# A change to a kernel

A Trainium2 kernel in raw Bass. Each change is traced through the code before it is run; then its result is given, and at the end why.

## The inputs

From the reference program:

~~~python
kernel_name = 'mk_adj_ffn_d2_adj_r2_dc3b48'
~~~

The reference program's inputs, by name, type and shape:

~~~text
x: float32 [32, 256, 128]
adj: float32 [32, 256, 256]
L0_gnn_W_rel: float32 [128, 128]
L0_gnn_b_rel: float32 [128]
L0_gnn_W_root: float32 [128, 128]
L0_gnn_ln_gamma: float32 [128]
L0_gnn_ln_beta: float32 [128]
L0_ffn_Wr: float32 [128, 8]
L0_ffn_br: float32 [8]
L0_ffn_W1: float32 [8, 128, 256]
L0_ffn_b1: float32 [8, 256]
L0_ffn_W2: float32 [8, 256, 128]
L0_ffn_b2: float32 [8, 128]
L0_ffn_gamma: float32 [128]
L0_ffn_beta: float32 [128]
L1_gnn_W_t: float32 [128, 128]
L1_gnn_b_t: float32 [128]
L1_gnn_W_h: float32 [128, 128]
L1_gnn_theta: float32 [128, 128]
L1_ffn_router_w: float32 [8, 128]
L1_ffn_w1: float32 [8, 341, 128]
L1_ffn_w2: float32 [8, 128, 341]
L1_ffn_w3: float32 [8, 341, 128]
~~~

## The kernel

This version passes the check below. Parts that the changes do not touch are left out, as marked.

~~~python
import concourse.bass as bass
from concourse import mybir
from contextlib import ExitStack
P = 128
UNROLL = 4
PEEL = 12
LN_EPS = 1e-5
DEG_EPS = 1e-6
def pipeline(eng, count, lag, step, peel=PEEL, until=None, later=None, start=0):
    whole = count // UNROLL
    for n in range(start, peel):
        step(n, n % UNROLL)
    for first, end, do in ((peel, whole * UNROLL, step),) if until is None else ((peel, until, step), (until, whole * UNROLL, later)):
        with eng.Fori(first // UNROLL, end // UNROLL) as g:
            for u in range(UNROLL):
                do(g * UNROLL + u, u)
    for n in range(whole * UNROLL, count + lag):
        do(n, n % UNROLL)
# ... lines 19 to 22 left out
def live(n, lag, count):
    return not isinstance(n, int) or 0 <= n - lag < count
def reused(eng, done, m, depth, per=1):
    if not isinstance(m, int) or m >= depth:
        eng.wait_ge(done, (m - depth + 1) * per)
def build(nc, x, adj, W_rel, b_rel, W_root, g_gamma, g_beta, Wr, br, W1, b1, W2, b2, f_gamma, f_beta,
# ... lines 29 to 33 left out
    B, S, D = x.shape
    T = S // P
    NT = B * T
    E, _, F = W1.shape
    FC = F // P
    K = 2
    H = w1.shape[1]
    HC = -(-H // P)
    HL = H - (HC - 1) * P
    BLOCKS = 2
    NTB = NT // BLOCKS
    NGB = NTB * K + E
    NG = BLOCKS * NGB
    ROW = D + 4
# ... lines 48 to 50 left out
    with ctx:
        def sb(name, shape, dt=F32):
            return ctx.enter_context(nc.sbuf_tensor(name, shape, dt))
        def pb(name, shape):
            return ctx.enter_context(nc.psum_tensor(name, shape, F32))
        def sem(name):
            return ctx.enter_context(nc.semaphore(name))
        def dram(name, shape, dt=F32):
# ... lines 59 to 71 stand in the diff
        cols = sb("cols", [D, NROW])
        Wg = sb("Wg", [D, 2, D])
        cen = sb("cen", [P, P])
        mixT = sb("mixT", [P, P])
# ... lines 76 to 81 stand in the diff
        br_b = sb("br_b", [P, E])
        b2_sb = sb("b2_sb", [E, D])
        fgam = sb("fgam", [P, D])
        fbet = sb("fbet", [P, D])
# ... lines 86 to 101 left out
        Wc = sb("Wc", [D, 3, D])
        bt_row = sb("bt_row", [1, D])
        norm = sb("norm", [P, NT])
# ... lines 105 to 112 stand in the diff
        etab_f = sb("etab_f", [1, NG + 8])
        gidx = sb("gidx", [P, NGB])
        tok_id = sb("tok_id", [P, NT])
# ... lines 116 to 122 stand in the diff
        W1b = sb("W1b", [P, 4, K, F])
        W2b = sb("W2b", [P, 4, K, FC, D])
        gT = sb("gT", [P, 2, K, FC, S])
        xb = sb("xb", [P, 4, T, D])
        yb = sb("yb", [P, 4, T, D])
        xbeta = sb("xbeta", [P, 4, T, D])
        AJ = sb("AJ", [P, 4, T, S])
        AT = sb("AT", [P, 4, T, S])
        mv = sb("mv", [P, 4, T, 2])
        st = sb("st", [P, 2, T, 6])
        nm = sb("nm", [P, 4, T])
# ... lines 134 to 146 stand in the diff
        hrel = sb("hrel", [P, 2, T, D + 1])
        mv1 = sb("mv1", [P, 2, T, 2])
        st1 = sb("st1", [P, 2, T, 6])
        q1 = sb("q1", [P, 2, T])
        xp = sb("xp", [P, 2, T, D])
        PS = pb("PS", [P, 8, 512])
        ps = [PS[:, i] for i in range(8)]
# ... lines 154 to 158 left out
        b2flat = b2b[:].rearrange("p b c -> p (b c)")
        w2flat = W2b[:].rearrange("p a k c d -> p (a k c d)")
# ... lines 161 to 172 left out
        mn = wflat[:, 1024:1536].rearrange("p (a t c) -> p a t c", a=2, t=T)
        ee = wflat[:, 1536:2048].rearrange("p (a t c) -> p a t c", a=2, t=T)
# ... lines 175 to 205 stand in the diff
        def tokens(t, m):
            return t[:, bass.ds(m * T, T), :]
        def tile(t, m):
            return t[:, bass.ds(m, 1), :].rearrange("p o c -> p (o c)")
        s_id = sem("s_id"); s_ones = sem("s_ones"); s_row = sem("s_row"); s_wg = sem("s_wg"); s_colp = sem("s_colp"); s_col = sem("s_col"); s_cen = sem("s_cen"); s_mix = sem("s_mix"); s_wgp = sem("s_wgp"); s_wgm = sem("s_wgm")
        x_in = [sem(f"x_in{i}") for i in range(4)]
# ... lines 212 to 218 stand in the diff
        s_cst = sem("s_cst"); rlink = sem("rlink"); route0_ps = sem("route0_ps"); route0_in = sem("route0_in"); r_sub = sem("r_sub"); r_exp = sem("r_exp")
        r_b2 = sem("r_b2"); r_b2w = sem("r_b2w"); r_b2d = sem("r_b2d"); r_b2b = sem("r_b2b"); r_eidx = sem("r_eidx")
        w_in = [sem(f"w_in{i}") for i in range(4)]
        f_h = sem("f_h"); f_g = sem("f_g"); f_y = sem("f_y"); f_xn = sem("f_xn"); f_xb = sem("f_xb"); f_xbeta = sem("f_xbeta")
        f_sum = sem("f_sum"); f_st = sem("f_st"); f_q = sem("f_q"); f_pow = sem("f_pow"); f_n = sem("f_n"); f_gm = sem("f_gm"); x2_rdy = sem("x2_rdy")
        s_wc = sem("s_wc"); c_deg = sem("c_deg"); c_norm = sem("c_norm")
        ws_in = sem("ws_in")
        wp_ps = sem("wp_ps"); wp_sb = sem("wp_sb")
# ... lines 227 to 237 stand in the diff
        o_in = [sem(f"o_in{i}") for i in range(4)]; o_b = sem("o_b"); o_out = [sem(f"o_out{i}") for i in range(4)]
        z_in = sem("z_in"); z_b = sem("z_b"); z_out = sem("z_out")
# ... lines 240 to 244 left out
        L_Y, L_SUM, L_N, L_X2 = 1, 2, 4, 5
# ... lines 246 to 252 stand in the diff
        N_XT, N_H, N_MUL, N_HT, N_Y, N_SC = 1, 2, 3, 4, 5, 6
        def tiles_beside(n):
            j = 2 * (n - ROUTE)
            return range(j, j + 2 if n < B + LAG4 - 1 else NTB)
        @block.sync
        def _(sp):
# ... lines 259 to 261 left out
            def load_raw(e):
                for i, w in enumerate((w1, w3)):
                    raw = w13_raw[e][:, i * HC * P:(i + 1) * HC * P].rearrange("p (c d) -> p c d", c=HC)
                    sp.dma_start(raw[:, 0:HC - 1], w[e, 0:(HC - 1) * P].rearrange("(c p) d -> p c d", p=P)).then_inc(ws_in, 16)
                    sp.dma_start(raw[0:HL, HC - 1], w[e, (HC - 1) * P:H]).then_inc(ws_in, 16)
                sp.dma_start(w2_raw[e], w2[e]).then_inc(ws_in, 16)
            def load(n, u):
                if live(n, 0, B):
                    reused(sp, q_rdy, n, 4, per=3)
                    sp.dma_start(tokens(X, n), x[bass.ds(n, 1)].rearrange("o (p t) c -> p (o t) c", p=P)).then_inc(x_in[u], 16)
# ... lines 272 to 320 left out
            def load_adjT(n, u):
                if isinstance(n, int) and n == 4:
                    sp.wait_ge(pad_out, 4)
                if isinstance(n, int) and n >= 4:
                    part = slots_dram[(n - 4) * (NG // 8) * P:(n - 3) * (NG // 8) * P]
                    sp.dma_start(part.rearrange("(g p) c -> p g c", p=P), pad_row[:].unsqueeze(1).to_broadcast([P, NG // 8, ROW])).then_inc(d_pad, 16)
                reused(sp, c_hom, n, 4)
                sp.dma_start(AT[:, u].rearrange("p t i -> p (t i)"), adjT_dram[bass.ds(n, 1)].rearrange("o p f -> p (o f)")).then_inc(at_in[u], 16)
            pipeline(sp, B, 0, load_adjT)
            for u in range(4):
                sp.wait_ge(d_sc[u], 16 * K * (NTB // 4))
            def load_slots(n, u):
                reused(sp, e_gate, n, 4, per=2)
                reused(sp, e_xt, n, 4)
                sp.dma_start(XS[:, u], slots_dram[bass.ds(n * P, P)]).then_inc(e_in[u], 16)
            pipeline(sp, NGB, 0, load_slots, peel=4)
            for i in range(2):
                sp.wait_ge(d_sc[i], 16 * K * (NTB // 4 + NTB // 2))
            for_more(sp, NGB, GIVEN, load_slots)
            for u in range(4):
                sp.wait_ge(e_sc[u], 16 * (NGB // 4))
            def store_sum(j):
                sp.wait_ge(z_b, j * 2 + 2)
                sp.dma_start(out[bass.ds(j, 1)].rearrange("b (p t) c -> p (b t) c", p=P), z_sum.rearrange("p (t c) -> p t c", c=D)).then_inc(z_out, 16)
            def load_slots_and_y(n, u):
                load_slots(n, u)
                if u == 1:
# ... lines 348 to 350 left out
                    for k, ybuf in enumerate((z_y1, z_y2)):
                        sp.dma_start(ybuf.rearrange("p (t c) -> p t c", c=D), y_dram[bass.ds(j * T * P + k * NT * P, T * P)].rearrange("(p t) c -> p t c", p=P)).then_inc(z_in, 16)
# ... lines 353 to 358 left out
            sp.wait_ge(z_out, 16 * (NTB // 2))
# ... lines 360 to 367 left out
        def _(gp):
# ... lines 369 to 389 left out
            def step(n, u):
                if live(n, 0, B):
# ... lines 392 to 396 left out
                    gp.tensor_tensor(ab[:, u, 1], q[:, u, 0], nm[:, u], ALU.mult).then_inc(ab_a, 1)
                m = n - L_XX
                if live(n, L_XX, B):
                    v = (u - L_XX) % 4
                    gp.wait_ge(ab_a, m + 1)
# ... lines 402 to 404 left out
                    last.then_inc(xx_rdy, 1)
                m = n - L_X1
                if live(n, L_X1, B):
                    gp.wait_ge(q1_rdy, (m + 1) * 2)
                    gp.tensor_tensor(rstd1[:, bass.ds(m * T, T)], q1[:, (u - L_X1) % 2], half[:, 0:T], ALU.pow).then_inc(pow1, 1)
                    gp.wait_ge(pow1, m + 1)
                    gp.tensor_tensor(bias1[:, bass.ds(m * T, T)], rstd1[:, bass.ds(m * T, T)], nm1[:, (u - L_X1) % 2], ALU.mult).then_inc(nb1, 1)
            for n in range(B + LAG1):
                step(n, n % UNROLL)
            gp.wait_ge(c_deg, 1)
            gp.tensor_tensor(norm[:], norm[:], half[:], ALU.pow).then_inc(c_norm, 1)
# ... lines 416 to 421 stand in the diff
                        gp.wait_ge(r_b2b, n * 4 + 16)
                    gp.wait_ge(f_xn, n + 1)
                    gp.tensor_tensor(xb[:, u], xb[:, u], b2b[:, bass.ds(n, 1), :].to_broadcast([P, T, D]), ALU.add).then_inc(f_xb, 1)
                m = n - L_SUM
                if live(n, L_SUM, B):
                    reused(gp, x2_rdy, m, 4)
                    gp.tensor_tensor(xbeta[:, (u - L_SUM) % 4], tokens(X, m), fbet[:].unsqueeze(1).to_broadcast([P, T, D]), ALU.add).then_inc(f_xbeta, 1)
                    gp.wait_ge(f_q, (m + 1) * 2)
                    v = (u - L_SUM) % 4
                    gp.tensor_tensor(q[:, v, 0], q[:, v, 0], half[:, 0:T], ALU.pow).then_inc(f_pow, 1)
# ... lines 432 to 455 stand in the diff
            pipeline(gp, ROUTE, 0, gnn1, peel=16, start=LAG3)
            gp.wait_ge(d_pad, 8 * 16)
# ... lines 458 to 464 stand in the diff
                    v = (u - N_SC) % 4
                    gp.wait_ge(e_ys, m + 1)
                    gp.indirect_dma_start(y_dram, bass.IndirectOffsetOnAxis(ap=scatter_i[:, m:m + 1].bitcast(mybir.dt.uint32), axis=0),
                                          YS[:, v], None, bounds_check=K * NT * P - 1, oob_is_err=False).then_inc(e_sc[v], 16)
# ... lines 469 to 475 stand in the diff
        def _(act):
            act.wait_ge(s_colp, 1)
            act.activation(cols[:], ps_z[0][:, 0:NROW], ACT.Copy).then_inc(s_col, 1)
            act.wait_ge(s_col, 1)
            act.activation(bet_D[:], cols[:, 1:2], ACT.Copy, scale=1.0 / D).then_inc(s_col, 1)
            act.wait_ge(s_col, 2)
            act.wait_ge(s_cen, 1)
            act.activation(mixT[:], cen[:], ACT.Identity, scale=cols[:, 0:1], bias=bet_D[:]).then_inc(s_mix, 1)
            act.wait_ge(s_wgp, 1)
            act.activation(Wg[:].rearrange("p a c -> p (a c)"), ps_z[1][:, 0:2 * D], ACT.Copy).then_inc(s_wgm, 1)
            def step(n, u):
                m = n - L_XPT
                if live(n, L_XPT, B):
                    act.wait_ge(xp_ps, m + 1)
                    act.activation(X0T[:, bass.ds(m * S, S)], ps_xp[:, 0:S], ACT.Identity, accum_out=tok_sum[:, bass.ds(m, 1)]).then_inc(xp_sb, 1)
# ... lines 491 to 541 left out
            act.activation(b2w[:], ps[0][0:B, 0:D], ACT.Copy).then_inc(r_b2w, 1)
            act.wait_ge(route0_in, IN_DONE)
            def ffn0(n, u):
                m = n - L_N
                if live(n, L_N, B):
                    v = (u - L_N) % 4
                    act.wait_ge(f_nb, m + 1)
                    for t in range(T):
# ... lines 550 to 555 stand in the diff
                    last.then_inc(f_xn, 1)
                    reused(act, f_y, n, 2)
                    for k in range(K):
                        act.wait_ge(f_h, n * K + k + 1)
                        for c in range(FC):
# ... lines 561 to 573 stand in the diff
                act.activation(R_all[1][:, of_block], R_all[0][:, of_block], ACT.Exp).then_inc(q_exp, 1)
            def gnn1(n, u):
                m = n - M_X3
                if live(n, M_X3, B):
                    act.wait_ge(c_mn, m + 1)
                    reused(act, x3_rdy, m, 2)
                    act.activation(ee[:, (u - M_X3) % 2], mn[:, (u - M_X3) % 2], ACT.Exp).then_inc(c_exp, 1)
                m = n - M_PR
                if live(n, M_PR, B):
                    v = (u - M_PR) % 4
                    pp = PS[:, 2 + 2 * (v % 2):4 + 2 * (v % 2)]
                    act.wait_ge(c_p, m + 1)
                    reused(act, c_hom, m, 2)
                    reused(act, c_o, m, 4, per=3)
                    for t in range(T):
                        last = act.activation(hrel[:, v % 2, t, 0:D], pp[:, t, 0:D], ACT.Copy, scale=norm[:, bass.ds(m * T + t, 1)])
                    last.then_inc(c_f1, 1)
                    act.activation(het[:, v], pp[:, :, D:2 * D], ACT.Copy)
                    act.activation(th[:, v], pp[:, :, 2 * D:3 * D], ACT.Tanh, scale=0.5).then_inc(c_pr, 1)
                m = n - M_Z3
# ... lines 594 to 612 stand in the diff
                    if first and (not isinstance(n, int) or n > M_P):
                        act.wait_ge(c_p, n - M_P)
                    if second and (not isinstance(n, int) or n > M_LG):
                        act.wait_ge(c_lgp, n - M_LG)
                    part = slice(0 if first else S, 2 * S if second else S)
                    act.activation(turned[:, u % 2, part], ps[0][:, part], ACT.Copy).then_inc(c_xT, 1)
            for k in range(LAG3):
                ffn0(B + k, k % UNROLL)
                if k == 1:
                    act.wait_ge(f_y, B)
                    act.wait_ge(c_norm, 1)
# ... lines 624 to 637 stand in the diff
                    v = (u - N_MUL) % 4
                    act.wait_ge(e_h, m + 1)
                    reused(act, e_hh, m, 2)
                    act.activation(sg[:, v % 2], ps[1 + v % 2][:, 0:H], ACT.Silu).then_inc(e_silu, 1)
                m = n - N_Y
                if live(n, N_Y, NG):
                    v = (u - N_Y) % 4
                    act.wait_ge(e_y, m + 1)
                    act.wait_ge(e_gate, (m + 1) * 2)
                    if not isinstance(m, int) or m >= 4:
                        act.wait_ge(e_sc[v], (m - v) * 4)
                    act.activation(YS[:, v], ps[6 + v % 2][:, 0:D], ACT.Copy, scale=gate[:, bass.ds(m, 1)]).then_inc(e_ys, 1)
                m = n - N_HT
                if live(n, N_HT, NG):
                    v = (u - N_HT) % 4
# ... lines 653 to 664 stand in the diff
            def store(n, u):
                act.wait_ge(o_b, n * 2 + 2)
                act.dma_start(out[bass.ds(n * 2 + B // BLOCKS, 2)].rearrange("b (p t) c -> p b t c", p=P), ya[:, u].rearrange("p (b t c) -> p b t c", t=T, c=D)).then_inc(o_out[u], 16)
            pipeline(act, NTB // 4, 0, store, peel=4)
            for u in range(4):
                act.wait_ge(o_out[u], 16 * (NTB // 16))
# ... lines 671 to 679 stand in the diff
            def mean_of(v):
                return v[:, :, 0:1].rearrange("p t o -> p (t o)")
            def step(n, u):
                m = n - L_X1
                new, old = live(n, 0, B), live(n, L_X1, B)
                v = (u - L_X1) % 4
                pc = ps_cv[v % 2].rearrange("p (t c) -> p t c", t=T)
                if new:
                    held(x_in[u], (n - u) * 4 + 16)
                    for t in range(T):
                        dve.bn_stats(st[:, u % 2, t], tile(X, n * T + t)).then_inc(stat, 1)
                if old:
                    dve.wait_ge(xx_rdy, m + 1)
                    dve.wait_ge(cv_ps, m + 1)
                    dve.scalar_tensor_tensor(tokens(X, m), pc[:, :, 0:D], 0.0, xx[:, v], ALU.max, ALU.add).then_inc(x1_rdy, 1)
# ... lines 695 to 781 left out
            def ffn0(n, u):
                m, k = n - L_SUM, n - L_X2
                new, old = live(n, L_SUM, B), live(n, L_X2, B)
# ... lines 785 to 812 left out
            def qlink_(ins):
                qlinks[0] += 1
                ins.then_inc(qlink, 1)
                dve.wait_ge(qlink, qlinks[0])
# ... lines 817 to 820 left out
            def route(b):
                def blk(t):
                    return t[:, b * NTB:(b + 1) * NTB]
                R = [blk(r) for r in R_all]
                v_ = [blk(v) for v in v_all]
                dve.wait_ge(c_lg, (b + 1) * B // BLOCKS)
                qlink_(dve.tensor_reduce(v_[0], blk(lgt), AX.X, ALU.max))
                dve.tensor_tensor(R[0], blk(lgt), oe(v_[0]), ALU.subtract).then_inc(q_sub, 1)
# ... lines 829 to 833 left out
                for k in range(K):
# ... lines 835 to 839 left out
                    if k == 0:
                        qlink_(dve.scalar_tensor_tensor(R[0], hot[k], -2.0, R[0], ALU.mult, ALU.add))
                dve.tensor_tensor(R[4], hot[0], hot[1], ALU.add).then_inc(q_M, 1)
                qlink_(dve.tensor_tensor(v_[0], top[0], top[1], ALU.add))
                qlink_(dve.tensor_scalar(v_[1], v_[0], 1e-9, None, ALU.add))
# ... lines 845 to 854 stand in the diff
                for e in range(E):
                    dve.tensor_tensor_scan(col(R[6], e), ones[:, 0:NTB], col(R[5], e), 0.0, ALU.mult, ALU.add).then_inc(q_read, 1)
# ... lines 857 to 865 left out
                qlink_(dve.tensor_scalar(cnt[4], cnt[3], float(P), float(b * NGB * P), ALU.mult, ALU.add))
                qlink_(dve.tensor_tensor(R[5], R[5], ot(cnt[4]), ALU.add))
                qlink_(dve.tensor_tensor(R[5], ps[1][:, 0:NTB * E].rearrange("p (t e) -> p t e", e=E), R[5], ALU.add))
# ... lines 869 to 875 stand in the diff
                qlink_(dve.tensor_reduce(etab_b, etmp, AX.X, ALU.add))
                qlink_(dve.tensor_scalar(etab_b, etab_b, float(E - 1), None, ALU.min))
                steps = slice(b * NGB + N_H, (b + 1) * NGB + N_Y)
# ... lines 879 to 888 left out
                dve.memset(hold[:], 0.0).then_inc(q_etab, 1)
            def col(t, c):
                return t[:, :, c:c + 1].rearrange("p t c -> p (t c)")
            def gnn1(n, u):
                m = n - M_LGC
# ... lines 894 to 907 stand in the diff
                    for t in range(T):
                        last = dve.scalar_tensor_tensor(dd[:, v % 2, t], ps[6][:, t * D:(t + 1) * D], norm[:, bass.ds(m * T + t, 1)], het[:, v, t], ALU.mult, ALU.subtract)
                    last.then_inc(c_o, 1)
# ... lines 911 to 951 stand in the diff
                    dve.wait_ge(f_y, B)
                    dve.wait_ge(f_xb, B)
                gnn1(k, k % UNROLL)
# ... lines 955 to 961 left out
            def ffn1(n, u):
                m = n - N_MUL
                if live(n, N_MUL, NG):
                    v = (u - N_MUL) % 4
                    dve.wait_ge(e_silu, m + 1)
                    reused(dve, e_ht, m, 2)
                    dve.tensor_tensor(hh[:, v % 2, 0:H], ps[3 + v % 2][:, 0:H], sg[:, v % 2], ALU.mult).then_inc(e_hh, 1)
                m = n - N_XT
                if live(n, N_XT, NG):
                    v = (u - N_XT) % 4
                    dve.wait_ge(e_xt, m + 1)
                    reused(dve, e_h, m, 2)
                    dve.tensor_copy(xsT[:, v % 2], ps[0][:, 0:P]).then_inc(e_xT, 1)
                    dve.tensor_scalar(isk1[:, v], XS[:, v, D + 2:D + 3], etab[:, bass.ds(m, 1)], None, ALU.is_equal).then_inc(e_is, 1)
                m = n - N_XT
                if live(n, N_XT, NG):
                    v = (u - N_XT) % 4
                    dve.wait_ge(e_is, m + 1)
                    dve.scalar_tensor_tensor(gate[:, bass.ds(m, 1)], isk1[:, v], XS[:, v, D + 1:D + 2], XS[:, v, D:D + 1], ALU.mult, ALU.add).then_inc(e_gate, 1)
                    dve.scalar_tensor_tensor(scatter_i[:, bass.ds(m, 1)], isk1[:, v], -float(NT * P), XS[:, v, D + 3:D + 4], ALU.mult, ALU.add).then_inc(e_gate, 1)
# ... lines 982 to 1004 left out
        def _(pe):
# ... lines 1006 to 1103 left out
            pe.transpose(ps[3][0:E, 448:448 + B], rt[5][:], ident[0:B, 0:B]).then_inc(route0_ps, 1)
# ... lines 1105 to 1107 left out
            pe.wait_ge(wp_sb, E)
            pe.matmul(ps[0][0:B, 0:D], wd8[:], b2_sb[:], start=True, stop=True).then_inc(r_b2, 1)
# ... lines 1110 to 1115 stand in the diff
                    reused(pe, f_g, n, 2, per=K * FC)
                    for k in range(K):
# ... lines 1118 to 1121 left out
                if live(n, L_Y, B):
                    v = (u - L_Y) % 4
                    pe.wait_ge(f_g, (m + 1) * K * FC)
                    reused(pe, f_sum, m, 2, per=2)
                    for k in range(K):
                        for t in range(T):
                            at = (k * T + t) * D
# ... lines 1129 to 1132 left out
            def ranks(b):
                chosen = R_all[4][:, b * NTB:(b + 1) * NTB].rearrange("p t e -> p (t e)")
                pe.wait_ge(q_M, b + 1)
                if b > 0:
                    pe.wait_ge(q_done, b)
                pe.matmul(ps[1][:, 0:NTB * E], tri[:], chosen, start=True, stop=True)
                pe.matmul(ps[1][:, NTB * E:2 * NTB * E], ones[:], chosen, start=True, stop=True).then_inc(q_rank, 1)
            def gnn1(n, u):
                first, second = live(n, M_ZT, B), live(n, M_Z3T, B)
                if first or second:
                    if not isinstance(n, int) or n > M_ZT:
                        pe.wait_ge(c_xT, n - M_ZT)
                    if first:
                        pe.wait_ge(c_z, n - M_ZT + 1)
                        for t in range(T):
                            last = pe.transpose(ps[0][:, t * P:(t + 1) * P], z[:, u % 2, t], ident[:])
# ... lines 1149 to 1155 stand in the diff
                    v = (u - M_HOM) % 4
                    pe.wait_ge(at_in[v], (m - v) * 4 + 16)
# ... lines 1158 to 1164 left out
                if live(n, M_LG, B):
                    v = (u - M_LG) % 4
                    pe.wait_ge(c_xT, m + M_Z3T - M_ZT + 1)
# ... lines 1168 to 1172 left out
                if live(n, M_P, B):
# ... lines 1174 to 1177 left out
                    for t in range(T):
                        pe.matmul(pp[:, t, 0:3 * D], turned[:, (u - 1) % 2, t * P:(t + 1) * P], Wc[:].rearrange("p a c -> p (a c)"), start=True, stop=False)
                        last = pe.matmul(pp[:, t, 2 * D:3 * D], ones[0:1, :], bt_row[:], start=False, stop=True)
                    last.then_inc(c_p, 1)
# ... lines 1182 to 1191 stand in the diff
            ranks(1)
            pe.wait_ge(q_etab, BLOCKS)
            pe.wait_ge(wp_sb, E)
            pe.wait_ge(wp_sb, E)
            def ffn1(n, u):
                both = pe.value_load(etab_i[0:1, bass.ds(n, 1)], min_val=0, max_val=E * E - 1)
                e_of_h, e_of_y = both % E, both // E
                m = n - N_Y
                if live(n, N_Y, NG):
                    v = (u - N_Y) % 4
                    pe.wait_ge(e_hT, m + 1)
                    reused(pe, e_ys, m, 2)
                    for c in range(HC):
                        h = P if c < HC - 1 else HL
                        last = pe.matmul(ps[6 + v % 2][:, 0:D], hhT[0:h, v % 2, c], w2T[0:h, bass.ds(e_of_y, 1), c].rearrange("p o d -> p (o d)"), start=(c == 0), stop=(c == HC - 1))
                    last.then_inc(e_y, 1)
                m = n - N_XT
                if live(n, N_XT, NG):
                    v = (u - N_XT) % 4
                    pe.wait_ge(e_in[v], (m - v) * 4 + 16)
                    reused(pe, e_xT, m, 1)
                    pe.transpose(ps[0][:, 0:P], XS[:, v, 0:D], ident[:]).then_inc(e_xt, 1)
                m = n - N_HT
                if live(n, N_HT, NG):
                    v = (u - N_HT) % 4
                    pe.wait_ge(e_hh, m + 1)
                    reused(pe, e_hT, m, 1)
                    for c in range(HC):
                        last = pe.transpose(ps[5][:, c * P:(c + 1) * P], hh[:, v % 2, c * P:(c + 1) * P], ident[:])
                    last.then_inc(e_ht, 1)
                m = n - N_H
                if live(n, N_H, NG):
                    v = (u - N_H) % 4
                    pe.wait_ge(e_xT, m + 1)
                    reused(pe, e_silu, m, 2)
                    reused(pe, e_hh, m, 2)
                    pe.matmul(ps[1 + v % 2][:, 0:H], xsT[:, v % 2], w1T[:, bass.ds(e_of_h, 1)].rearrange("p o h -> p (o h)"), start=True, stop=True)
                    pe.matmul(ps[3 + v % 2][:, 0:H], xsT[:, v % 2], w3T[:, bass.ds(e_of_h, 1)].rearrange("p o h -> p (o h)"), start=True, stop=True).then_inc(e_h, 1)
# ... lines 1230 to 1248 left out
~~~

## The check

Each version is built for the chip and then run in the instruction-level simulator with its race detector on. The run must end, and the outputs must be finite and agree with the reference within bounds. A version can fail by a data race, a semaphore race, a deadlock, NaN or inf, wrong values, a read of memory that it has not written, or a refusal by the build. The simulator fills memory that was never written with NaN and refuses most reads of bytes that still belong to an earlier tile. The race detector takes semaphore waits and drains, with what follows from them, as order. Queue order serves between TensorE's matmuls and transposes, except in the row-tile case below; on another engine it does not order a compute instruction's write after an earlier compute instruction's read, whatever the distance. It also counts as data races, when nothing orders them, two engines on one PSUM bank and 32-partition quadrant, reads included; two matmuls from different row tiles of one tiling mode into one bank and quadrant; and two Pool instructions in which different Q7 cores both read or both write the same 16 partitions, the cores being counted from each operand's start partition. A wait on an engine's compute instruction covers its earlier compute instructions. Most reads of SBUF or PSUM bytes last written under another tensor's name are refused, padding included.

## Change 1, to the kernel above

~~~diff
--- before.py
+++ after.py
@@ -59,13 +59,13 @@
             return nc.dram_tensor(name, shape, dt, kind="Internal").ap()
         adjT_dram = dram("adjT_dram", (B, P, T * S))
         X = sb("X", [P, NT, D])
-        X0T = sb("X0T", [D, B * S])
+        rows_sb = sb("rows_sb", [P, NT, ROW])
         tok_sum = sb("tok_sum", [D, B])
         deg = sb("deg", [P, NT])
         bias1 = sb("bias1", [P, NT])
         rstd1 = sb("rstd1", [P, NT])
         ident = sb("ident", [P, P])
-        hold = sb("hold", [1, 1])
+        hold = sb("hold", [1, 3])
         half = sb("half", [P, NT])
         NROW = 2 + 8
         rows = sb("rows", [NROW, D])
@@ -76,6 +76,7 @@
         over_D = sb("over_D", [P, P])
         brel_row = sb("brel_row", [1, D])
         bet_D = sb("bet_D", [D, 1])
+        X0T = rows_sb[:].rearrange("p t c -> p (t c)")[:, 0:B * S]
         ones = sb("ones", [P, P])
         one_S = sb("one_S", [P, P])
         Wr_sb = sb("Wr_sb", [D, E])
@@ -105,8 +106,8 @@
         w1T = sb("w1T", [D, E, H])
         w3T = sb("w3T", [D, E, H])
         w2T = sb("w2T", [P, E, HC, D])
-        bias3 = sb("bias3", [P, NT])
-        rstd3 = sb("rstd3", [P, NT])
+        LAG_ST3 = 8
+        rstd = sb("rstd", [P, B + LAG_ST3, 2, T])
         tri = sb("tri", [P, P])
         etab = sb("etab", [P, NG])
         etab_i = sb("etab_i", [1, NG + 8], mybir.dt.int32)
@@ -116,7 +117,7 @@
         pad_row = sb("pad_row", [P, ROW])
         slots_dram = dram("slots_dram", (NG * P, ROW))
         y_dram = dram("y_dram", (K * NT * P, D))
-        dispatch_i = sb("dispatch_i", [P, 4, K], mybir.dt.int32)
+        slot_i = sb("slot_i", [P, NT, K], mybir.dt.int32)
         scatter_i = sb("scatter_i", [P, NG], mybir.dt.int32)
         isk1 = sb("isk1", [P, 4, 1])
         gate = sb("gate", [P, NG])
@@ -134,13 +135,12 @@
         nb = sb("nb", [P, 4, T])
         ab = sb("ab", [P, 4, 2, T])
         nm1 = sb("nm1", [P, 2, T])
-        mvc = sb("mvc", [P, 4, T, 2])
-        stc = sb("stc", [P, 2, T, 6])
+        mvc = sb("mvc", [P, 4, 2, T, 2])
+        stc = sb("stc", [P, 2, 2, T, 6])
         nmc = sb("nmc", [P, 4, T])
         nbc = sb("nbc", [P, 4, T])
         qc = sb("qc", [P, 4, 2, T])
         q = sb("q", [P, 4, 2, T])
-        x0 = sb("x0", [P, 2, T, D])
         z = sb("z", [P, 2, T, D])
         xx = sb("xx", [P, 4, T, D])
         hT = sb("hT", [D, 4, S])
@@ -175,31 +175,31 @@
         lgt = b2flat[:, 0:NT * E].rearrange("p (t e) -> p t e", e=E)
         SR = NT * E
         R_all = [b2flat[:, SR * (i + 1):SR * (i + 2)].rearrange("p (t e) -> p t e", e=E) for i in range(7)]
-        x0flat = X0T[:]
-        at = [0]
-        def carve(*shape):
-            n = 1
-            for d in shape:
-                n *= d
-            v = x0flat[:, at[0]:at[0] + n]
-            at[0] += n
-            if len(shape) == 1:
-                return v
-            names = "abcd"[:len(shape)]
-            return v.rearrange(f"p ({' '.join(names)}) -> p {' '.join(names)}", **dict(zip(names, shape)))
-        XR = carve(4, ROW)
-        XS = carve(4, ROW)
-        xsT = carve(2, P)
-        sg = carve(2, H)
-        hh = carve(2, HC * P)
-        hhT = carve(2, HC, P)
-        YS = carve(4, D)
-        pay = carve(NT, 4)
-        slot = carve(NT, K)
-        v_all = [carve(NT) for _ in range(8)]
-        etmp = carve(NGB, E)
-        cnt = [carve(E) for _ in range(6)]
-        cnt_i = carve(E).bitcast(mybir.dt.int32)
+        def carver(flat):
+            at = [0]
+            def carve(*shape):
+                n = 1
+                for d in shape:
+                    n *= d
+                v = flat[:, at[0]:at[0] + n]
+                at[0] += n
+                if len(shape) == 1:
+                    return v
+                names = "abcd"[:len(shape)]
+                return v.rearrange(f"p ({' '.join(names)}) -> p {' '.join(names)}", **dict(zip(names, shape)))
+            return carve
+        in_w2b = carver(w2flat)
+        XS = in_w2b(4, ROW)
+        xsT = in_w2b(2, P)
+        sg = in_w2b(2, H)
+        YS = in_w2b(4, D)
+        in_xb, in_yb, in_xbeta = (carver(t[:].rearrange("p a t c -> p (a t c)")) for t in (xb, yb, xbeta))
+        hh = in_xb(2, HC * P)
+        hhT = in_yb(2, HC, P)
+        v_all = [in_xbeta(NT) for _ in range(8)]
+        cnt = [in_xbeta(E) for _ in range(6)]
+        cnt_i = in_xbeta(E).bitcast(mybir.dt.int32)
+        etmp = b2flat[:, SR * 3:SR * 3 + NGB * E].rearrange("p (g e) -> p g e", e=E)
         ya = AJ[:].rearrange("p a t s -> p a (t s)")
         ybb = AT[:].rearrange("p a t s -> p a (t s)")
         z_y1, z_y2, z_sum = ya[:, 0, 0:2 * D], ybb[:, 0, 0:2 * D], ya[:, 1, 0:2 * D]
@@ -212,7 +212,7 @@
         adj_in = [sem(f"adj_in{i}") for i in range(4)]
         at_ps = sem("at_ps"); at_sb = sem("at_sb"); at_out = [sem(f"at_out{i}") for i in range(4)]
         stat = sem("stat"); pow0 = sem("pow0"); q_rdy = sem("q_rdy")
-        ab_a = sem("ab_a"); nb1 = sem("nb1"); f_nb = sem("f_nb"); c_nb = sem("c_nb"); c_nb3 = sem("c_nb3"); z_rdy = sem("z_rdy"); xx_rdy = sem("xx_rdy")
+        ab_a = sem("ab_a"); nb1 = sem("nb1"); f_nb = sem("f_nb"); c_nb3 = sem("c_nb3"); z_rdy = sem("z_rdy"); xx_rdy = sem("xx_rdy")
         z_ps = sem("z_ps"); hT_rdy = sem("hT_rdy"); hr_ps = sem("hr_ps"); hr_rdy = sem("hr_rdy")
         cv_ps = sem("cv_ps"); cv_read = sem("cv_read"); x1_rdy = sem("x1_rdy"); stat1 = sem("stat1"); q1_rdy = sem("q1_rdy"); pow1 = sem("pow1")
         xp_rdy = sem("xp_rdy"); xp_ps = sem("xp_ps"); xp_sb = sem("xp_sb")
@@ -227,11 +227,11 @@
         at_in = [sem(f"at_in{i}") for i in range(4)]
         c_st = sem("c_st"); c_q = sem("c_q"); c_pow = sem("c_pow"); c_z = sem("c_z"); c_zt = sem("c_zt"); c_xT = sem("c_xT"); c_p = sem("c_p")
         c_f1 = sem("c_f1"); c_pr = sem("c_pr"); c_hom = sem("c_hom"); c_o = sem("c_o"); c_mn = sem("c_mn"); c_exp = sem("c_exp")
-        c_t2 = sem("c_t2"); x3_rdy = sem("x3_rdy"); c_st3 = sem("c_st3"); c_q3 = sem("c_q3"); c_pow3 = sem("c_pow3"); c_z3 = sem("c_z3");
+        c_t2 = sem("c_t2"); x3_rdy = sem("x3_rdy"); c_st3 = sem("c_st3"); c_q3 = sem("c_q3"); c_z3 = sem("c_z3"); c_wcp = sem("c_wcp"); c_wc = sem("c_wc");
         c_lgp = sem("c_lgp"); c_lg = sem("c_lg")
         qlink = sem("qlink"); q_sub = sem("q_sub"); q_exp = sem("q_exp"); q_M = sem("q_M"); q_rank = sem("q_rank"); q_read = sem("q_read"); q_done = sem("q_done"); q_etab = sem("q_etab")
         pad_out = sem("pad_out"); d_pad = sem("d_pad")
-        d_row = sem("d_row"); d_sc = [sem(f"d_sc{i}") for i in range(4)]
+        d_sc = [sem(f"d_sc{i}") for i in range(4)]
         e_in = [sem(f"e_in{i}") for i in range(4)]
         e_xt = sem("e_xt"); e_xT = sem("e_xT"); e_is = sem("e_is"); e_gate = sem("e_gate"); e_h = sem("e_h"); e_silu = sem("e_silu"); e_hh = sem("e_hh")
         e_ht = sem("e_ht"); e_hT = sem("e_hT"); e_y = sem("e_y"); e_ys = sem("e_ys"); e_sc = [sem(f"e_sc{i}") for i in range(4)]
@@ -246,7 +246,7 @@
         PS_LOGITS, PS_LOAD, PS_INDEX, PS_HOT, PS_B1, PS_DENSE = range(1, 7)
         IN_PROBS, IN_INDEX, IN_HOT, IN_WEIGHT, IN_DENSE, IN_DENSE_T, IN_DONE = range(1, 8)
         LAG3 = L_X2
-        M_Z, M_ZT, M_P, M_PR, M_HOM, M_O, M_X3, M_Z3, M_Z3T, M_LG, M_LGC = 1, 2, 3, 4, 5, 6, 7, 8, 9, 10, 11
+        M_Z, M_ZT, M_P, M_PR, M_HOM, M_O, M_X3, M_ST3, M_Z3, M_Z3T, M_LG, M_LGC = 1, 2, 3, 4, 5, 6, 7, LAG_ST3, 9, 10, 11, 12
         LAG4 = M_LGC
         ROUTE = B // BLOCKS + M_LGC
         GIVEN = NG - 2 * NTB
@@ -416,6 +416,8 @@
             gp.wait_ge(r_b2w, 1)
             gp.dma_start(b2w_dram, b2w[:]).then_inc(r_b2d, 16)
             gp.wait_ge(s_cst, 96)
+            gp.tensor_scalar(fbet[:], fbet[:], -1.0, None, ALU.add).then_inc(s_cst, 16)
+            gp.wait_ge(s_cst, 112)
             def ffn0(n, u):
                 if live(n, 0, B):
                     if u == 0:
@@ -432,24 +434,36 @@
                     gp.wait_ge(f_pow, m + 1)
                     gp.tensor_tensor(nb[:, v], q[:, v, 0], nm[:, v], ALU.mult).then_inc(f_nb, 1)
             pipeline(gp, B, 0, ffn0)
-            def dispatch(j, v):
-                gp.wait_ge(d_row, j + 1)
+            def dispatch(j):
+                gp.wait_ge(q_done, 1 + j // NTB)
                 for k in range(K):
-                    gp.indirect_dma_start(slots_dram, bass.IndirectOffsetOnAxis(ap=dispatch_i[:, v, k:k + 1].bitcast(mybir.dt.uint32), axis=0),
-                                          XR[:, v], None).then_inc(d_sc[v], 16)
+                    gp.indirect_dma_start(slots_dram, bass.IndirectOffsetOnAxis(ap=slot_i[:, j, k:k + 1].bitcast(mybir.dt.uint32), axis=0),
+                                          rows_sb[:, j], None).then_inc(d_sc[j % 4], 16)
             def gnn1(n, u):
-                if live(n, 0, B):
-                    gp.wait_ge(c_q, (n + 1) * 2)
-                    gp.tensor_tensor(qc[:, u, 0], qc[:, u, 0], half[:, 0:T], ALU.pow).then_inc(c_pow, 1)
-                    reused(gp, c_z, n, 4)
-                    gp.wait_ge(c_pow, n + 1)
-                    gp.tensor_tensor(nbc[:, u], qc[:, u, 0], nmc[:, u], ALU.mult).then_inc(c_nb, 1)
+                m = n - M_Z
+                if live(n, M_Z, B):
+                    gp.wait_ge(c_pow, m + 1)
+                    reused(gp, c_zt, m, 2)
+                    scale = rstd[:, bass.ds(m, 1), 0].rearrange("p o t -> p (o t)").unsqueeze(2).to_broadcast([P, T, D])
+                    gp.tensor_tensor(z[:, (u - M_Z) % 2], tokens(X, m), scale, ALU.mult).then_inc(c_z, 1)
                 m = n - M_X3
                 if live(n, M_X3, B):
-                    gp.wait_ge(c_q3, (m + 1) * 2)
-                    gp.tensor_tensor(rstd3[:, bass.ds(m * T, T)], q1[:, (u - M_X3) % 2], half[:, 0:T], ALU.pow).then_inc(c_pow3, 1)
-                    gp.wait_ge(c_pow3, m + 1)
-                    gp.tensor_tensor(bias3[:, bass.ds(m * T, T)], rstd3[:, bass.ds(m * T, T)], nm1[:, (u - M_X3) % 2], ALU.mult).then_inc(c_nb3, 1)
+                    gp.wait_ge(c_exp, m + 1)
+                    gp.wait_ge(c_t2, m + 1)
+                    gp.tensor_tensor(tokens(X, m), tokens(X, m), ee[:, (u - M_X3) % 2], ALU.add).then_inc(x3_rdy, 1)
+                first, second = live(n, 0, B), live(n, M_ST3, B)
+                if first or second:
+                    kinds = slice(0 if first else 1, 2 if second else 1)
+                    gp.wait_ge(c_q, n + 1)
+                    gp.tensor_tensor(rstd[:, bass.ds(n, 1), kinds].rearrange("p o k t -> p (o k t)"), qc[:, u, kinds].rearrange("p k t -> p (k t)"),
+                                     half[:, 0:(kinds.stop - kinds.start) * T], ALU.pow).then_inc(c_pow, 1)
+                if second:
+                    m = n - M_ST3
+                    w = (u - M_ST3) % 4
+                    gp.wait_ge(c_pow, n + 1)
+                    gp.wait_ge(c_q3, m + 1)
+                    reused(gp, c_z3, m, 4)
+                    gp.tensor_tensor(nbc[:, w], rstd[:, bass.ds(n, 1), 1].rearrange("p o t -> p (o t)"), nmc[:, w], ALU.mult).then_inc(c_nb3, 1)
             for k in range(LAG3):
                 ffn0(B + k, k % UNROLL)
                 gnn1(k, k % UNROLL)
@@ -458,7 +472,7 @@
             for n in range(ROUTE, B + LAG4):
                 gnn1(n, n % UNROLL)
                 for j in tiles_beside(n):
-                    dispatch(j, j % 4)
+                    dispatch(j)
             def give(n, u):
                 m = n - N_SC
                 if live(n, N_SC, NG):
@@ -469,7 +483,7 @@
             def give_and_dispatch(n, u):
                 give(n, u)
                 if u % 2 == 0:
-                    dispatch(NTB + n // 2, u // 2)
+                    dispatch(NTB + n // 2)
             for n in range(NG + N_SC):
                 (give_and_dispatch if n < 2 * NTB else give)(n, n % UNROLL)
         @block.scalar
@@ -550,6 +564,9 @@
                         last = act.activation(yb[:, v, t], yb[:, v, t], ACT.Identity, scale=q[:, v, 0, t:t + 1], bias=nb[:, v, t:t + 1])
                     last.then_inc(f_n, 1)
                 if live(n, 0, B):
+                    if isinstance(n, int) and n == 4:
+                        act.wait_ge(c_wcp, 1)
+                        act.activation(Wc[:].rearrange("p a c -> p (a c)"), ps[6][:, 0:3 * D], ACT.Copy).then_inc(c_wc, 1)
                     reused(act, f_sum, n, 4, per=2)
                     for t in range(T):
                         last = act.activation(xb[:, u, t], tile(X, n * T + t), ACT.Identity, scale=rstd1[:, bass.ds(n * T + t, 1)], bias=bias1[:, bass.ds(n * T + t, 1)])
@@ -561,13 +578,6 @@
                             act.activation(gT[:, u % 2, k, c], ps[(u % 2) * K + k][:, c * S:(c + 1) * S], ACT.Gelu,
                                            bias=b1s[:, bass.ds(n, 1), k, c:c + 1].rearrange("p b c -> p (b c)")).then_inc(f_g, 1)
             pipeline(act, B, 0, ffn0)
-            def rows_out(j, v, turns):
-                if not isinstance(turns, int) or turns > 0:
-                    act.wait_ge(d_sc[v], turns * (16 * K))
-                one = bass.ds(j, 1)
-                act.activation(XR[:, v, 0:D], tile(X, j), ACT.Identity, scale=rstd3[:, one], bias=bias3[:, one])
-                act.activation(XR[:, v, D:ROW], pay[:, one].rearrange("p o c -> p (o c)"), ACT.Copy)
-                act.activation(dispatch_i[:, v], slot[:, one].rearrange("p o k -> p (o k)"), ACT.Copy).then_inc(d_row, 1)
             def route_exp(b):
                 of_block = slice(b * NTB, (b + 1) * NTB)
                 act.wait_ge(q_sub, b + 1)
@@ -594,19 +604,10 @@
                 if live(n, M_Z3, B):
                     v = (u - M_Z3) % 4
                     act.wait_ge(c_nb3, m + 1)
-                    if not isinstance(m, int) or m >= 2:
-                        act.wait_ge(c_zt, m - 2 + M_Z3T - M_ZT + 1)
-                    for t in range(T):
-                        last = act.activation(x0[:, v % 2, t], tile(X, m * T + t), ACT.Identity, scale=rstd3[:, bass.ds(m * T + t, 1)], bias=bias3[:, bass.ds(m * T + t, 1)])
+                    for t in range(T):
+                        last = act.activation(rows_sb[:, bass.ds(m * T + t, 1), 0:D].rearrange("p o c -> p (o c)"), tile(X, m * T + t), ACT.Identity,
+                                              scale=rstd[:, bass.ds(m + M_ST3, 1), 1, t:t + 1].rearrange("p o t -> p (o t)"), bias=nbc[:, v, t:t + 1])
                     last.then_inc(c_z3, 1)
-                m = n - M_Z
-                if live(n, M_Z, B):
-                    v = (u - M_Z) % 4
-                    act.wait_ge(c_nb, m + 1)
-                    reused(act, c_zt, m, 2)
-                    for t in range(T):
-                        last = act.activation(z[:, v % 2, t], tile(X, m * T + t), ACT.Identity, scale=qc[:, v, 0, t:t + 1], bias=nbc[:, v, t:t + 1])
-                    last.then_inc(c_z, 1)
                 first, second = live(n, M_ZT, B), live(n, M_Z3T, B)
                 if first or second:
                     act.wait_ge(c_zt, n - M_ZT + 1)
@@ -624,14 +625,9 @@
                 gnn1(k, k % UNROLL)
             pipeline(act, ROUTE, 0, gnn1, peel=16, start=LAG3)
             route_exp(0)
-            act.wait_ge(q_done, 1)
             for n in range(ROUTE, B + LAG4):
                 gnn1(n, n % UNROLL)
-                if n == B + M_Z3T:
-                    route_exp(1)
-                for j in tiles_beside(n):
-                    rows_out(j, j % 4, j // 4)
-            act.wait_ge(q_done, 2)
+            route_exp(1)
             def ffn1(n, u):
                 m = n - N_MUL
                 if live(n, N_MUL, NG):
@@ -653,12 +649,7 @@
                     act.wait_ge(e_ht, m + 1)
                     reused(act, e_y, m, 2)
                     act.activation(hhT[:, v % 2].rearrange("p c s -> p (c s)"), ps[5][:, 0:HC * P], ACT.Copy).then_inc(e_hT, 1)
-            def ffn1_and_rows(n, u):
-                ffn1(n, u)
-                if u % 2 == 0:
-                    rows_out(NTB + n // 2 if isinstance(n, int) else (n - u) // 2 + (NTB + u // 2), u // 2,
-                             NTB // 4 + (n // 4 if isinstance(n, int) else (n - u) // 4))
-            pipeline(act, GIVEN, 0, ffn1_and_rows, until=2 * NTB, later=ffn1)
+            pipeline(act, GIVEN, 0, ffn1)
             for_more(act, GIVEN, NG, ffn1)
             for n in range(NG, NG + N_SC):
                 ffn1(n, n % UNROLL)
@@ -671,9 +662,9 @@
             act.wait_ge(z_out, 16 * (NTB // 2))
         @block.vector
         def _(dve):
-            def held(done, value):
+            def held(done, value, at=0):
                 dve.wait_ge(done, value)
-                dve.memset(hold[:], 0.0)
+                dve.memset(hold[:, at:at + 1], 0.0)
             dve.wait_ge(s_ones, 8)
             def var_of(v):
                 return v[:, :, 1:2].rearrange("p t o -> p (t o)")
@@ -845,10 +836,10 @@
                 qlink_(dve.reciprocal(v_[0], v_[1]))
                 qlink_(dve.tensor_tensor(v_[6], top[0], v_[0], ALU.mult))
                 qlink_(dve.tensor_tensor(v_[7], top[1], v_[0], ALU.mult))
-                dve.tensor_copy(col(blk(pay), 0), v_[7])
-                dve.tensor_tensor(col(blk(pay), 1), v_[6], v_[7], ALU.subtract)
-                dve.tensor_scalar(col(blk(pay), 2), v_[4], -1.0, float(E), ALU.mult, ALU.add)
-                dve.tensor_scalar(col(blk(pay), 3), blk(tok_id), float(NT * P), None, ALU.add)
+                dve.tensor_copy(col(blk(rows_sb), D), v_[7])
+                dve.tensor_tensor(col(blk(rows_sb), D + 1), v_[6], v_[7], ALU.subtract)
+                dve.tensor_scalar(col(blk(rows_sb), D + 2), v_[4], -1.0, float(E), ALU.mult, ALU.add)
+                dve.tensor_scalar(col(blk(rows_sb), D + 3), blk(tok_id), float(NT * P), None, ALU.add)
                 dve.wait_ge(q_rank, b + 1)
                 tot = ps[1][:, NTB * E:2 * NTB * E].rearrange("p (t e) -> p t e", e=E)
                 qlink_(dve.tensor_copy(R[5], tot))
@@ -869,7 +860,7 @@
                 for k in range(K):
                     qlink_(dve.tensor_tensor(R[6], R[5], hot[k], ALU.mult))
                     qlink_(dve.tensor_reduce(v_[k], R[6], AX.X, ALU.add))
-                    qlink_(dve.tensor_copy(col(blk(slot), k), v_[k]))
+                    qlink_(dve.tensor_copy(col(blk(slot_i), k), v_[k]))
                 dve.memset(hold[:], 0.0).then_inc(q_done, 1)
                 etab_b = etab[:, b * NGB:(b + 1) * NGB]
                 qlink_(dve.tensor_tensor(etmp, oe(gidx[:], NGB), ot(cnt[2], NGB), ALU.is_ge))
@@ -894,14 +885,14 @@
                 if live(n, M_LGC, B):
                     dve.wait_ge(c_lgp, m + 1)
                     dve.tensor_scalar(lgt[:, bass.ds(m * T, T)], ps[7][:, 0:T * E].rearrange("p (t e) -> p t e", e=E), 1.0, None, ALU.mult).then_inc(c_lg, 1)
-                m, k = n - M_O, n - M_X3
-                new, mid, old = live(n, 0, B), live(n, M_O, B), live(n, M_X3, B)
-                v, w = (u - M_O) % 4, (u - M_X3) % 4
+                m, k = n - M_O, n - M_ST3
+                new, mid, old = live(n, 0, B), live(n, M_O, B), live(n, M_ST3, B)
+                v, w = (u - M_O) % 4, (u - M_ST3) % 4
                 if new:
                     if isinstance(n, int) and n <= LAG3:
                         dve.wait_ge(x2_rdy, n + 1 if n < LAG3 else B)
                     for t in range(T):
-                        dve.bn_stats(stc[:, u % 2, t], tile(X, n * T + t)).then_inc(c_st, 1)
+                        dve.bn_stats(stc[:, u % 2, 0, t], tile(X, n * T + t)).then_inc(c_st, 1)
                 if mid:
                     dve.wait_ge(c_hom, m + 1)
                     dve.wait_ge(c_pr, m + 1)
@@ -911,41 +902,37 @@
                 if new:
                     held(c_st, n * 2 * T + T)
                     for t in range(T):
-                        dve.bn_aggr(mvc[:, u, t], stc[:, u % 2, t]).then_inc(c_st, 1)
+                        dve.bn_aggr(mvc[:, u, 0, t], stc[:, u % 2, 0, t]).then_inc(c_st, 1)
                 if old:
-                    dve.wait_ge(c_exp, k + 1)
-                    dve.wait_ge(c_t2, k + 1)
-                    dve.scalar_tensor_tensor(tokens(X, k), ee[:, w % 2], -1.0, tokens(X, k), ALU.add, ALU.add).then_inc(x3_rdy, 1)
+                    held(x3_rdy, k + 1, 1)
+                    for t in range(T):
+                        dve.bn_stats(stc[:, u % 2, 1, t], tile(X, k * T + t)).then_inc(c_st3, 1)
                 if mid:
                     dve.wait_ge(c_o, m * 3 + 1)
                     dve.scalar_tensor_tensor(dd[:, v % 2], th[:, v], 1.0, dd[:, v % 2], ALU.add, ALU.mult).then_inc(c_o, 1)
-                if new:
-                    reused(dve, c_z, n, 4)
-                    dve.wait_ge(c_st, (n + 1) * 2 * T)
-                    dve.tensor_scalar(nmc[:, u], mean_of(mvc[:, u]), -1.0, None, ALU.mult).then_inc(c_q, 1)
-                    dve.tensor_scalar(qc[:, u, 0], var_of(mvc[:, u]), LN_EPS, None, ALU.add).then_inc(c_q, 1)
+                if old:
+                    held(c_st3, k * 2 * T + T, 2)
+                    for t in range(T):
+                        dve.bn_aggr(mvc[:, u, 1, t], stc[:, u % 2, 1, t]).then_inc(c_st3, 1)
                 if mid:
                     dve.wait_ge(c_o, m * 3 + 2)
                     dve.scalar_tensor_tensor(oo[:, v % 2], dd[:, v % 2], 0.5, het[:, v], ALU.mult, ALU.add).then_inc(c_o, 1)
+                if new or old:
+                    kinds = slice(0 if new else 1, 2 if old else 1)
+                    if new:
+                        dve.wait_ge(c_st, (n + 1) * 2 * T)
+                    if old:
+                        dve.wait_ge(c_st3, (k + 1) * 2 * T)
+                    reused(dve, c_pow, n, 4)
+                    dve.tensor_scalar(qc[:, u, kinds].rearrange("p k t -> p (k t)"), mvc[:, u, kinds, :, 1:2].rearrange("p k t o -> p (k t o)"), LN_EPS, None, ALU.add).then_inc(c_q, 1)
                 if old:
-                    held(x3_rdy, k + 1)
-                    for t in range(T):
-                        dve.bn_stats(st1[:, w % 2, t], tile(X, k * T + t)).then_inc(c_st3, 1)
+                    reused(dve, c_nb3, k, 4)
+                    dve.tensor_scalar(nmc[:, w], mean_of(mvc[:, u, 1]), -1.0, None, ALU.mult).then_inc(c_q3, 1)
                 if mid:
                     dve.wait_ge(c_o, m * 3 + 3)
                     reused(dve, c_exp, m, 2)
                     dve.tensor_scalar(mn[:, v % 2], oo[:, v % 2], 0.0, None, ALU.min).then_inc(c_mn, 1)
-                if old:
-                    held(c_st3, k * 2 * T + T)
-                    for t in range(T):
-                        dve.bn_aggr(mv1[:, w % 2, t], st1[:, w % 2, t]).then_inc(c_st3, 1)
-                if mid:
                     dve.scalar_tensor_tensor(tokens(X, m), oo[:, v % 2], 0.0, tokens(X, m), ALU.max, ALU.add).then_inc(c_t2, 1)
-                if old:
-                    reused(dve, c_nb3, k, 2)
-                    dve.wait_ge(c_st3, (k + 1) * 2 * T)
-                    dve.tensor_scalar(nm1[:, w % 2], mean_of(mv1[:, w % 2]), -1.0, None, ALU.mult).then_inc(c_q3, 1)
-                    dve.tensor_scalar(q1[:, w % 2], var_of(mv1[:, w % 2]), LN_EPS, None, ALU.add).then_inc(c_q3, 1)
             for k in range(LAG3):
                 ffn0(B + k, k % UNROLL)
                 if k == 1:
@@ -1110,6 +1097,8 @@
             pe.wait_ge(r_b2w, 1)
             pe.wait_ge(cv_read, B)
             pe.wait_ge(route0_in, IN_DONE)
+            pe.wait_ge(s_wc, 64)
+            pe.matmul(ps[6][:, 0:3 * D], cen[:], Wc[:].rearrange("p a c -> p (a c)"), start=True, stop=True).then_inc(c_wcp, 1)
             def ffn0(n, u):
                 if live(n, 0, B):
                     pe.wait_ge(w_in[u], (n - u) * 16 + 64)
@@ -1149,7 +1138,7 @@
                     if second:
                         pe.wait_ge(c_z3, n - M_Z3T + 1)
                         for t in range(T):
-                            last = pe.transpose(ps[0][:, S + t * P:S + (t + 1) * P], x0[:, (u - M_Z3T) % 2, t], ident[:])
+                            last = pe.transpose(ps[0][:, S + t * P:S + (t + 1) * P], rows_sb[:, (n - M_Z3T) * T + t, 0:D], ident[:])
                     last.then_inc(c_zt, 1)
                 m = n - M_HOM
                 if live(n, M_HOM, B):
@@ -1182,10 +1171,11 @@
             for k in range(LAG3):
                 ffn0(B + k, k % UNROLL)
                 if k == M_P:
-                    pe.wait_ge(s_wc, 64)
+                    pe.wait_ge(c_wc, 1)
                     pe.wait_ge(f_sum, B * 2)
                 gnn1(k, k % UNROLL)
-            pipeline(pe, ROUTE, 0, gnn1, peel=16, start=LAG3)
+            for n in range(LAG3, ROUTE):
+                gnn1(n, n % UNROLL)
             ranks(0)
             for n in range(ROUTE, B + LAG4):
                 gnn1(n, n % UNROLL)
~~~

### Trace

**Step 1. Hunks in order.**
- `rows_sb` [P, NT, ROW] replaces the tensor `X0T`, which becomes a view of it. `hold` grows to [1, 3].
- `bias3` and `rstd3` go. `rstd` [P, B+8, 2, T] comes.
- `dispatch_i` becomes `slot_i` [P, NT, K].
- `mvc` and `stc` gain a kind axis. `x0` goes.
- The carves move: `XS, xsT, sg, YS` into `W2b`, `hh` into `xb`, `hhT` into `yb`, `v_all, cnt` into `xbeta`, `etmp` into `b2flat`.
- Semaphores: `c_nb`, `c_pow3`, `d_row` go. `c_wcp`, `c_wc` come.
- `M_ST3`=8 is inserted, so M_Z3..M_LGC are 9..12.
- Pool: `fbet` minus 1; `dispatch(j)` on `d_sc[j % 4]`; `z`, X3 and a merged pow in `gnn1`.
- Scalar: copies centred `Wc` from `ps[6]`; `rows_out` goes; M_Z3 writes `rows_sb`.
- Vector: `held` takes a column; payload goes to `rows_sb`, slots to `slot_i`; statistics are merged.
- PE: centring matmul into `ps[6]`; transposes from `rows_sb`; one static loop.

**Step 2. Sizes.** Transposes of [P, D] into a full bank column block give D = 128. `ps[0][:, part]` up to 2*S gives T = 2, S = 256. `R_all` runs to 8*SR of `b2flat`, and two NTB*E fields share one bank, which fits B = 32, E = 8, NT = 64, NTB = 32, NGB = 72, NG = 144, ROW = 132. `X0T` needs 64*128 = 8192 of 64*132 = 8448 columns. It fits.

**Step 3. Merged variance and pow.** Vector increments `c_q` once for each n with `new or old`, n = 0..39 without a gap. Pool waits `c_q, n + 1` and increments `c_pow` once. At n = 0 the kinds are 0:1, at n = 20 0:2, at n = 39 1:2. `rstd` index 39 is inside 40. Is `qc[:, u]` rewritten too soon? `reused(dve, c_pow, n, 4)` at n = 20 waits for 17, which is pow 16, the previous user of slot 0.

**Step 4. `mvc` and `stc` reuse.** `bn_aggr` at n writes the `mvc` slot that `tensor_scalar` read at n-4. Does an order exist on Vector? `held(c_st, n * 2 * T + T)` waits on Vector's own later `bn_stats`, and such a wait covers earlier Vector instructions. Kind 1 has `held(c_st3, k * 2 * T + T, 2)` in the same place. The two `stc` slots are covered by the previous trip's full waits on `c_st` and `c_st3`.

**Step 5. `z` on Pool.** For m, `c_pow >= m + 1` covers `rstd[m]`. `reused(gp, c_zt, m, 2)` covers the transpose of m-2. X at m is overwritten by Vector at n = m+6 behind `c_hom, m + 1`, which descends from `c_z`.

**Step 6. X3 and the folded constant.** `fbet` minus 1 leaves X2 lower by 1. The variance does not change, and `cen` applied to `Wc` removes a constant, provided `cen` is the centring matrix (its fill is left out). Pool then adds exp(min) and restores the ELU. Pool waits `c_exp` and `c_t2` at m+1, and Vector's statistics wait `x3_rdy, k + 1`. The ordering is present.

**Step 7. `Wc`.** PE waits `s_wc, 64`, then increments `c_wcp`. Scalar at n = 4 copies and increments `c_wc`, and PE waits `c_wc, 1` at k = M_P. The output is 384 fp32 columns, inside one 2 KiB bank, as the Trainium skill's PSUM page requires. The issuing point of the `Wc` loads and the bank of ffn0's second matmul are left out, so nothing is claimed there.

**Step 8. New aliases.** `XS` lies in `W2b`, whose other views (lines 161 to 172) are left out. Its first load follows the four waits `d_sc[u], 16 * K * (NTB // 4)`. The last block-0 dispatch follows Pool's gnn1(43), hence `c_t2` for all images and the end of the gnn1 intermediates up to M_O. `v_all` needs 8*64 + 7*8 = 568 of 1024 columns in `xbeta`, after `x2_rdy` reached B. `etmp` covers 1536..2112 of `b2flat`, which is R[2] and the head of R[3]. It is written after `q_done`, and R[4], the PE operand, starts at 2560. `hh` lies in `xb`, whose old data is finite and under the same name.

**Step 9. Dispatch data.** `rows_out` took its waits with it: `q_done`, and the `d_sc` waits guarding XR reuse. Rows are now permanent, so XR reuse no longer exists. Is `rows_sb[:, j, 0:D]` complete? `q_done` follows `c_lg`, which follows the transposes, which follow `c_z3`. This is ordered.

**Step 10. `d_sc` counts, block 0.** `tiles_beside` gives j = 0..31 for n = 28..43. Each `d_sc[j % 4]` receives 8 tiles * K * 16 = 256. Sync waits `16 * K * (NTB // 4)` = 256 on all four. This is met.

**Step 11. `d_sc` counts, block 1.** The old call was `dispatch(NTB + n // 2, u // 2)`. With u in {0, 2} only indices 0 and 1 were used, each taking 16 more tiles, total 24*32 = 768. The new call is `dispatch(NTB + n // 2)` with `d_sc[j % 4]`. n = 0 gives j = 32, index 0; n = 2 gives 33, index 1; n = 4 gives 34, index 2; n = 6 gives 35, index 3; n = 62 gives 63, index 3. Each semaphore takes 8 more tiles, so the final value is 16*32 = 512.

Was the consumer changed? Sync has `for i in range(2): sp.wait_ge(d_sc[i], 16 * K * (NTB // 4 + NTB // 2))`, and no hunk touches it. It asks 2*16*(8+16) = 768. Printed code has no other increment of `d_sc`, and NTB/4 + NTB/2 exceeds NTB/2 for any size.

**Step 12. Consequence.** Sync stops after `load_slots` for n = 0..71. `for_more(sp, NGB, GIVEN, load_slots)` never issues load 72. PE waits `e_in[0], 72 * 4 + 16` = 304 and gets 288. Scalar, Vector and Pool then wait on `e_ht`, `e_xt` and `e_ys` for ever.

**Step 13. Weighing.** The statistics, `z`, X3 and alias changes are ordered by the printed lines. The `d_sc` target of 768 against a reachable 512 is certain on every schedule. The hidden places of steps 7 and 8 are only possibilities. The forecast is a hang at the start of the second block's expert loads.

Verdict before the run: it deadlocks (chance of passing: 3 in 100).

### Result

The version failed with a semaphore race.

~~~text
SemaphoreRace: Pool (I-2565) increments semaphore 216:d_sc0 from 256 to 272 and is not ordered after SP (I-908)'s wait for it >= 256, which can be met by Pool (I-2233) (incremented it to 16), Pool (I-2236) (incremented it to 32), Pool (I-2285) (incremented it to 48), Pool (I-2288) (incremented it to 64), Pool (I-2337) (incremented it to 80), Pool (I-2340) (incremented it to 96), Pool (I-2383) (incremented it to 112), Pool (I-2386) (incremented it to 128), Pool (I-2429) (incremented it to 144), Pool (I-2432) (incremented it to 160), Pool (I-2475) (incremented it to 176), Pool (I-2478) (incremented it to 192), Pool (I-2509) (incremented it to 208), Pool (I-2512) (incremented it to 224), Pool (I-2537) (incremented it to 240), Pool (I-2540) (incremented it to 256) and also by Pool (I-2236) (incremented it to 32), Pool (I-2285) (incremented it to 48), Pool (I-2288) (incremented it to 64), Poo
~~~

## Trying a fix

The message is cut at its end. SP waits `d_sc[0]` for 16 * K * (NTB // 4) = 256, the sixteen listed Pool increments. Pool's increment to 272 is the first `dispatch(32)` scatter, ordered neither after SP's wait nor after those sixteen completions. Removing `rows_out` took away Scalar's `d_sc` waits, which had reached Pool through `d_row`. Step 9 dropped them as mere XR protection. Pool must wait for 256 on all four semaphores before block 1; once there is enough, since nothing later waits for an intermediate value. Step 11's fault is separate and also real: `j % 4` brings each semaphore to 16 * K * (NTB // 2) = 512, while SP asks 768 of two. SP must ask 512 of all four, or it hangs and leaves two unchecked.

~~~diff
--- before.py
+++ after.py
@@ -335,6 +335,6 @@
                 sp.dma_start(XS[:, u], slots_dram[bass.ds(n * P, P)]).then_inc(e_in[u], 16)
             pipeline(sp, NGB, 0, load_slots, peel=4)
-            for i in range(2):
-                sp.wait_ge(d_sc[i], 16 * K * (NTB // 4 + NTB // 2))
+            for i in range(4):
+                sp.wait_ge(d_sc[i], 16 * K * (NTB // 2))
             for_more(sp, NGB, GIVEN, load_slots)
             for u in range(4):
@@ -481,4 +481,6 @@
                     gp.indirect_dma_start(y_dram, bass.IndirectOffsetOnAxis(ap=scatter_i[:, m:m + 1].bitcast(mybir.dt.uint32), axis=0),
                                           YS[:, v], None, bounds_check=K * NT * P - 1, oob_is_err=False).then_inc(e_sc[v], 16)
+            for i in range(4):
+                gp.wait_ge(d_sc[i], 16 * K * (NTB // 4))
             def give_and_dispatch(n, u):
                 give(n, u)
~~~

Pool's four waits put every block 1 increment after the increments that SP's first waits count. They need only block 0 scatters already issued, so they add no cycle. SP's second waits then ask for exactly the final 512 on each semaphore, with no later increment to race. The remaining risk is a second fault in the new aliases or the left-out lines, which the first race may have hidden; the printed orderings there look sound. Chance of passing: 82 in 100.

The patched version passed the check.

The pass confirms that the two hunks together suffice. Neither was run alone, so the hang at 768 was not observed, and the patched version was not run on a chip. The patch cures the race and gives up an overlap: no block 1 scatter is issued while any block 0 scatter is in flight. "Pool must wait for 256 on all four semaphores" asked too much: the wait on `d_sc[3]` is not needed against this race. Its first block 1 increment belongs to tile 35, which `give_and_dispatch` issues at n = 6, after `give` has waited for `e_ys` to reach 1. That count descends from SP's load 0, which SP issues after its four waits. Only tiles 32, 33 and 34, on indices 0 to 2, come before such a wait. A wait in `dispatch` for `j >= NTB`, on `d_sc[j % 4]` alone, would order less.

## Why change 1 failed

For a wait for at least a count, an increment that the wait did not count is safe when it is ordered after the wait, or after the increments that the wait counted. The Trainium skill's DMA page agrees: DMAs in flight that share a semaphore can fill each other's count. Before the change `act.wait_ge(d_sc[v], turns * (16 * K))`, with `turns` = 8 for tile 32, gave the second order.

A chip could be harmed too: `load_slots` could read `slots_dram` before a row landed. The page reports stale data from such sharing; this kernel was not run on one.

The trace in hindsight. Step 9 went wrong. It listed the removed `d_sc` waits and dismissed them as "guarding XR reuse", assuming they had one purpose. Step 10 checked only that the count is reached ("This is met"), and not whether tile 32, which step 11 puts on index 0, could add to it before SP's wait had passed. `gp.wait_ge(q_done, 1 + j // NTB)` is the only gate left in `dispatch`, and nothing in it follows a completed dispatch.

Steps 11 and 12 recount correctly: a hang would follow the race (not run alone). It is a second fault, which the patched version lacks, since SP there asks each semaphore for its final total. Step 13 ranked it first, although the reported increment concerns SP's earlier wait.

To carry over. When a change removes a wait, even one that seems only to guard a buffer, check whether it also kept later increments out of another engine's wait for an intermediate count. Such a wait, for at least a count, is safe if each increment that it does not count is ordered after the increments that it counts, or after the wait.
